# Relative-position attention followed by a gated mixture-of-experts feed-forward layer

A Trainium2 kernel in raw Bass, and a series of changes to it. Each change is traced through the code, then its result is given.

The prologue projects the inputs, splits the queries, keys and position terms into BF16 parts and stores these in DRAM. The attention part then runs 32 units, one per batch and head, as a software pipeline over slots. For each unit the sync engine stores the relative scores `raw` to `ring` in DRAM and reloads them with a row step of `2 * S - 1`, which skews them into `skew`. The tensor engine adds base scores and transposed `skew` blocks in `nat`, the vector engine takes the maxima from it, and transposed scores pass through `Exp` on the scalar engine into `probs`. Explicit semaphores order the engines and the DMAs; two buffers of `skew`, `raw`, `near` and `nat` alternate by unit or tile.

## The inputs

The reference program's inputs, by name, type and shape:

~~~text
L0_attn_x: float32 [2, 1024, 128]
L0_attn_Wq: float32 [128, 128]
L0_attn_bq: float32 [128]
L0_attn_Wk: float32 [128, 128]
L0_attn_bk: float32 [128]
L0_attn_Wv: float32 [128, 128]
L0_attn_bv: float32 [128]
L0_attn_Wo: float32 [128, 128]
L0_attn_bo: float32 [128]
L0_attn_Wpk: float32 [128, 128]
L0_attn_bpk: float32 [128]
L0_attn_Wpq: float32 [128, 128]
L0_attn_bpq: float32 [128]
L0_attn_rel_emb: float32 [128, 128]
L0_ffn_W1: float32 [8, 128, 256]
L0_ffn_b1: float32 [8, 256]
L0_ffn_W3: float32 [8, 128, 256]
L0_ffn_b3: float32 [8, 256]
L0_ffn_W2: float32 [8, 256, 128]
L0_ffn_b2: float32 [8, 128]
L0_ffn_Wg: float32 [128, 8]
L0_ffn_bg: float32 [8]
L0_ffn_Wf: float32 [128, 128]
L0_ffn_bf: float32 [128]
~~~

## The kernel

This version passes the check below. Parts that the changes do not touch are left out, as marked.

~~~python
import concourse.bass as bass
from concourse import mybir
from contextlib import ExitStack
F32 = mybir.dt.float32
BF16 = mybir.dt.bfloat16
F32R = mybir.dt.float32r
ALU = mybir.AluOpType
ACT = mybir.ActivationFunctionType
AX_X = mybir.AxisListType.X
B, T, D = 2, 1024, 128
H, DK = 16, 8
P = 128
NT = T // P
UNITS = B * H
S = 128
HALF = S // 2
ROWS = 48
NEAR = 3 * P
QH = 512
SCALE = 1.0 / 24.0 ** 0.5
LOW = -3.0e38
NE, HID = 8, 256
EPS = 1e-5
B_L, A_L, B_R, A_R, BASE_ROWS, M_ROW, T_ROWS = 48, 51, 54, 57, 60, 64, 66
Q_ORDER, K_ORDER = (0, 0, 0, 1, 1, 2), (0, 1, 2, 0, 1, 0)
SLOTS_BEFORE, SLOTS_AFTER = 2, 2
WARM_UP = 80
# ... lines 28 to 46 left out
def prologue(nc, a, scr, keep):
    ctx = ExitStack()
    with ctx:
        def sb(name, shape, dt=F32):
            return ctx.enter_context(nc.sbuf_tensor(name, shape, dt))
        def sem(name):
            return ctx.enter_context(nc.semaphore(name))
# ... lines 54 to 76 left out
        ps = [ctx.enter_context(nc.psum_tensor(f"pp{i}", [P, QH], F32)) for i in range(8)]
# ... lines 78 to 89 left out
        CHUNKS = [(0, 0), (1, 0), (0, 1), (2, 0), (1, 1)]
        W_T, QK0, POS, QK1, FAR_AT, V_AT, STEPS = 4, 6, 10, 11, 15, 17, 21
        def table_rows(queue, which, order, done):
            for r, part in enumerate(order):
                src = bass.AP(scr["tab"], part * P * 2 * S + which * S, [[2 * S, DK], [DK * 2 * S, H], [1, S]])
                queue.dma_start(keep["tab"][8 * r:8 * r + 8, which, :, :], src).then_inc(done, 16)
        @block.sync
        def _(sp):
# ... lines 98 to 108 left out
            def store_chunk(c):
                which, b = CHUNKS[c]
                sp.wait_ge(split, c + 1)
                if which == 2:
                    sp.dma_start(scr["far"][:], farparts).then_inc(keep["far_stored"], 16)
                    return
                for part in range(3):
# ... lines 116 to 121 left out
            for part in range(3):
                sp.dma_start(scr["tab"][part], posparts[:, part, :]).then_inc(tab_out, 16)
            store_chunk(1)
            sp.wait_ge(tab_out, 48)
# ... lines 126 to 139 left out
        def _(pool):
            nc.gpsimd.memset(turn[:], 0.0).then_inc(turned, 1)
            pool.wait_ge(turned, 1)
            nc.gpsimd.affine_select(out=turn[:], in_=turn[:], compare_op=ALU.not_equal, fill=1.0,
                                    base=-S, pattern=[[1, S]], channel_multiplier=1).then_inc(turned, 1)
            pool.wait_ge(turned, 2)
            nc.gpsimd.affine_select(out=turn[:], in_=turn[:], compare_op=ALU.not_equal, fill=1.0,
                                    base=0, pattern=[[1, S]], channel_multiplier=1).then_inc(turned, 1)
            nc.gpsimd.memset(keep["ident"][:], 0.0).then_inc(masks, 1)
            pool.wait_ge(masks, 1)
            nc.gpsimd.affine_select(out=keep["ident"][:], in_=keep["ident"][:], compare_op=ALU.not_equal, fill=1.0,
                                    base=0, pattern=[[-1, P]], channel_multiplier=1).then_inc(ident_ready, 1)
            nc.gpsimd.memset(zeros[:], 0.0).then_inc(zero_ready, 1)
            pool.dma_start(bv_row[:], a["L0_attn_bv"].partition_broadcast(P)).then_inc(brow_in, 16)
            pool.dma_start(keep["bo_row"][:], a["L0_attn_bo"].partition_broadcast(P)).then_inc(brow_in, 16)
            head_mask(nc, pool, hmask, masks, 1)
            nc.gpsimd.memset(keep["identb"][:], 0.0).then_inc(masks, 1)
            pool.wait_ge(masks, 5)
            nc.gpsimd.affine_select(out=keep["identb"][:], in_=keep["identb"][:], compare_op=ALU.not_equal, fill=1.0,
                                    base=0, pattern=[[-1, P]], channel_multiplier=1).then_inc(masks, 1)
            nc.gpsimd.memset(keep["cmask"][:], 1.0).then_inc(masks, 1)
            pool.wait_ge(masks, 7)
            nc.gpsimd.affine_select(out=keep["cmask"][:], in_=keep["cmask"][:], compare_op=ALU.is_ge, fill=0.0,
                                    base=-S, pattern=[[1, S]], channel_multiplier=1).then_inc(masks, 1)
            nc.gpsimd.memset(keep["pmask"][:], 1.0).then_inc(masks, 1)
            pool.wait_ge(masks, 9)
            for half, bound in ((0, HALF), (1, HALF + S)):
                m = keep["pmask"][half * HALF:(half + 1) * HALF, :]
                nc.gpsimd.affine_select(out=m, in_=m, compare_op=ALU.is_ge, fill=0.0,
                                        base=bound - 1 - half * HALF, pattern=[[-1, S]],
                                        channel_multiplier=-1).then_inc(masks, 1)
                pool.wait_ge(masks, 10 + half)
            nc.gpsimd.memset(zrow, 0.0).then_inc(rows_set, 1)
            nc.gpsimd.memset(keep["kst"][:], 1.0).then_inc(rows_set, 1)
            nc.gpsimd.memset(keep["qst"][:], 1.0).then_inc(rows_set, 1)
            pool.wait_ge(tab_out, 48)
            table_rows(pool, 1, Q_ORDER, tab_in)
            pool.wait_ge(tab_in, 16 * 6)
        @block.tensor
        def _(pe):
            pe.wait_ge(ident_ready, 1)
            step = 0
            def bank():
                if step >= 8:
                    pe.wait_ge(copied, step - 7)
                return ps[step % 8]
# ... lines 186 to 213 left out
            nc.tensor.matmul(o[:, 0:S], wT[:, 3, :], relT[:, 0, :], start=True, stop=True)
            nc.tensor.matmul(o[:, S:2 * S], wT[:, 4, :], relT[:, 1, :], start=True, stop=True).then_inc(pe_bank, 1)
            step += 1
            project(1)
            pe.wait_ge(ends_set, 1)
            pe.wait_ge(copied, FAR_AT)
            for g in range(2):
                o = bank()
                for bb in range(B):
                    for which in range(2):
                        r0 = 4 * H * bb + 2 * H * which
                        last = nc.tensor.matmul(o[r0:r0 + 2 * H, :], ends[:, which, :],
                                                qk[:, which, bb * T + g * QH:bb * T + (g + 1) * QH],
                                                start=True, stop=True)
                last.then_inc(pe_bank, 1)
                step += 1
            for g in range(4):
                o = bank()
                for i in range(4):
                    last = nc.tensor.matmul(o[:, i * P:(i + 1) * P], xT[:, (4 * g + i) * P:(4 * g + i + 1) * P],
                                            wT[:, 2, :], start=True, stop=True)
                last.then_inc(pe_bank, 1)
                step += 1
            assert step == STEPS
        def chunk_src(which, b):
            return far[:] if which == 2 else qk[:, which, b * T:(b + 1) * T]
        def chunk_part(which, b, part):
            return (farparts if which == 2 else parts[which])[:, part, b * T:(b + 1) * T]
        @block.scalar
        def _(act):
            copies = [0]
            def evacuate(step):
                act.wait_ge(pe_bank, step + 1)
                o = ps[step % 8]
                if step < 4:
                    nc.scalar.activation(xT[:, step * QH:(step + 1) * QH], o[:], ACT.Copy).then_inc(copied, 1)
                elif step == 4:
                    nc.scalar.activation(wT[:, 0:4, :].rearrange("p a b -> p (a b)"), o[:], ACT.Copy).then_inc(copied, 1)
# ... lines 252 to 259 left out
                elif step < FAR_AT:
                    bb, i = (0, step - QK0) if step < POS else (1, step - QK1)
                    which, g = i // 2, 2 * bb + i % 2
                    nc.scalar.activation(qk[:, which, g * QH:(g + 1) * QH], o[:], ACT.Identity,
                                         bias=bias[:, which:which + 1]).then_inc(copied, 1)
                else:
                    g = step - FAR_AT
                    nc.scalar.activation(far[:, g * QH:(g + 1) * QH], o[:], ACT.Copy).then_inc(copied, 1)
                copies[0] += 1
            def first(c):
                act.wait_ge(copied, copies[0])
                nc.scalar.activation(chunk_part(*CHUNKS[c], 0), chunk_src(*CHUNKS[c]), ACT.Copy).then_inc(first_part, 1)
            def second(c):
                act.wait_ge(rest_done, c + 1)
                nc.scalar.activation(chunk_part(*CHUNKS[c], 1), rest[:, c % 3, :], ACT.Copy).then_inc(second_part, 1)
# ... lines 275 to 299 left out
        def _(v):
            count = [0]
            def step(ins):
                count[0] += 1
                ins.then_inc(dve, 1)
                v.wait_ge(dve, count[0])
            def rest_parts(src, rem, out, done):
                step(nc.vector.tensor_tensor(rem, src, out[0], ALU.subtract))
                step(nc.vector.tensor_copy(out[1], rem))
                nc.vector.tensor_tensor(out[2], rem, out[1], ALU.subtract).then_inc(done, 1)
# ... lines 310 to 342 left out
            for g in range(4):
                v.wait_ge(pe_bank, V_AT + g + 1)
                nc.vector.tensor_tensor(keep["v"][:, 4 * g:4 * g + 4, :],
                                        ps[(V_AT + g) % 8][:].rearrange("p (t d) -> p t d", d=D),
                                        bv_row[:].unsqueeze(1).to_broadcast([P, 4, D]), ALU.add).then_inc(v_done, 1)
def attention(nc, a, scr, keep):
    ctx = ExitStack()
    with ctx:
        def sb(name, shape, dt=F32):
            return ctx.enter_context(nc.sbuf_tensor(name, shape, dt))
        def sem(name):
            return ctx.enter_context(nc.semaphore(name))
        ident, identb = keep["ident"], keep["identb"]
        tab = keep["tab"]
        qst, kst = ([keep[n][:, i] for i in range(4)] for n in ("qst", "kst"))
# ... lines 358 to 360 left out
        fix = sb("fix", [P, NT, S])
        skew = [sb(f"skew{i}", [P, 2, NT, NEAR]) for i in range(2)]
        near = [sb(f"near{i}", [P, NT, NEAR]) for i in range(2)]
        probs = keep["probs"]
        st = sb("st", [P, NT, 3])
        mx = sb("mx", [P, NT])
        mparts = sb("mparts", [P, 2, NT], BF16)
        mrow = sb("mrow", [2 * NT, P], BF16)
        pvs = [sb(f"pvs{i}", [P, QH]) for i in range(2)]
        m_hat = sb("m_hat", [P, NT])
        csum = sb("csum", [P, NT, DK + 1])
        crec = sb("crec", [P, NT])
        nat = [ctx.enter_context(nc.psum_tensor(f"nat{i}", [P, T], F32)) for i in range(2)]
        tps = [ctx.enter_context(nc.psum_tensor(f"tps{i}", [P, QH], F32)) for i in range(2)]
        pv = ctx.enter_context(nc.psum_tensor("pv", [P, QH], F32))
        misc = ctx.enter_context(nc.psum_tensor("misc", [P, QH], F32))
        misc_b = misc[:].bitcast(BF16)
        zeroed = sem("zeroed")
        raw_in = keep["raw_in"]
        unit_in = [sem(f"unit_in{i}") for i in range(4)]
        v_zero, v_ones, v_set = sem("v_zero"), sem("v_ones"), sem("v_set")
        raw_done, raw_copied = sem("raw_done"), sem("raw_copied")
        fix_done, rel_done, fix_early, rel_early = (sem(n) for n in ("fix_done", "rel_done", "fix_early", "rel_early"))
        skew_out = [sem(f"skew_out{i}") for i in range(2)]
        skew_in = [sem(f"skew_in{i}") for i in range(2)]
        nat_done, near_done, far_done = sem("nat_done"), sem("near_done"), sem("far_done")
        m_step, m_done, mT_done, m_copied, m_rows = (sem(n) for n in ("m_step", "m_done", "mT_done", "m_copied", "m_rows"))
        xb_done = sem("xb_done")
        m_hat_done, sub_done = sem("m_hat_done"), sem("sub_done")
        t_done, exp_done = sem("t_done"), sem("exp_done")
        pv_done, pv_copied = sem("pv_done"), sem("pv_copied")
        finT_done, fin_step, fin_done = sem("finT_done"), sem("fin_step"), sem("fin_done")
        LOADS = 3 + 3 + 2 + 2
        RAW_LOADS = 6
        def near_cols(t):
            return max(0, (t - 1) * P), min(T, (t + 2) * P)
        def far_pieces(t):
            lo, hi = near_cols(t)
            return [(i + 1, c0, c1) for i, (c0, c1) in enumerate(((0, lo), (hi, T))) if c1 > c0]
        FAR = [sum(len(far_pieces(t)) for t in range(n)) for n in range(NT + 1)]
        def slots():
            return range(-SLOTS_BEFORE, UNITS + SLOTS_AFTER)
        def unit(u):
            return 0 <= u < UNITS
        def rel_count(u, kind):
            return 2 * (u - 1) + kind + 1
        def t_tiles(s, t):
            u, i = (s - 1, t - 3) if t >= 3 else (s - 2, t + 5)
            return (u, (2 * i, 2 * i + 1)) if unit(u) else (u, ())
        PV_AT = {5: (1, 0), 7: (1, 1), 1: (2, 2), 3: (2, 3)}
        FIN_AT = 4
        MT_AT = 1
        RAW_AT = {2: 0, 3: 1, 5: 2, 6: 3}
        EARLY = SLOTS_BEFORE
        SUB_AT = {0: (0, 1), 1: (2, 3), 2: (4, 5), 3: (6, 7)}
        block = ctx.enter_context(nc.Block())
        @block.sync
        def _(sp):
            sp.wait_ge(keep["parts_stored"][0], 16 * 6)
            for s in slots():
                u = s + 2
                if u == H:
                    sp.wait_ge(keep["parts_stored"][1], 16 * 6)
                if unit(u) and u > 0:
                    i = u % 2
                    if u >= 2:
                        sp.wait_ge(raw_done, 4 * (u - 1))
                    load_parts(sp, scr["qparts"], u, Q_ORDER, rawq[i], raw_in[i])
                    load_parts(sp, scr["kparts"], u, K_ORDER, rawk[i], raw_in[i])
                u = s + 1
                if u == 0:
                    sp.wait_ge(keep["far_stored"], 16)
                if unit(u):
                    i = u % 4
                    if u >= 4:
                        sp.wait_ge(t_done, 16 * (u - 3))
                    done = unit_in[i]
                    load_parts(sp, scr["qparts"], u, Q_ORDER, qst[i], done)
                    load_parts(sp, scr["kparts"], u, K_ORDER, kst[i], done)
                    for kind, dst in enumerate((qst[i][A_L:A_L + 3], qst[i][A_R:A_R + 3], kst[i][B_L:B_L + 3, 0],
                                                kst[i][B_R:B_R + 3, 1])):
                        row = ((u // H) * 4 + kind) * H + u % H
                        sp.dma_start(dst, bass.AP(scr["far"], row * 3 * T, [[T, 3], [1, T]])).then_inc(done, 16)
                u = s + 1
                if unit(u):
                    i = u % 2
                    ring = i * 2 * NT * P * 2 * S
                    if u >= 2:
                        sp.wait_ge(skew_in[i], 32 * (u // 2))
                    for kind in range(2):
                        if u == 0:
                            sp.wait_ge(rel_early, kind + 1)
                        else:
                            sp.wait_ge(rel_done, rel_count(u, kind))
                        dst = bass.AP(scr["ring"], ring + kind * NT * P * 2 * S, [[2 * S, P], [P * 2 * S, NT], [1, S]])
                        sp.dma_start(dst, raw[i][:, kind, :, :]).then_inc(skew_out[kind], 16)
                    if u >= 2:
                        sp.wait_ge(near_done, NT * (u - 1))
                        sp.wait_ge(nat_done, NT * (u - 1))
                    for kind in range(2):
                        sp.wait_ge(skew_out[kind], 16 * (u + 1))
                        src = bass.AP(scr["ring"], ring + kind * NT * P * 2 * S,
                                      [[2 * S - 1, P], [P * 2 * S, NT], [1, 2 * S]])
                        sp.dma_start(skew[i][:, kind, :, HALF:HALF + 2 * S], src).then_inc(skew_in[i], 16)
        @block.gpsimd
        def _(pool):
            for i in range(2):
                for c in (0, NEAR - HALF):
                    nc.gpsimd.memset(skew[i][:, :, :, c:c + HALF].rearrange("p a t c -> p (a t) c"), 0.0)\
                        .then_inc(zeroed, 1)
            for i in range(2):
                nc.gpsimd.memset(vst[i][:], 0.0).then_inc(v_zero, 1)
            pool.wait_ge(v_zero, 2)
            for i in range(2):
                nc.gpsimd.memset(vst[i][:, :, DK:DK + 1], 1.0).then_inc(v_ones, 1)
            def set_v(u):
                if u >= 2:
                    pool.wait_ge(pv_done, 4 * (u - 1))
                else:
                    pool.wait_ge(v_ones, 2)
                b, h = u // H, u % H
                nc.gpsimd.tensor_copy(vst[u % 2][:, :, 0:DK], keep["v"][:, b * NT:(b + 1) * NT, h * DK:(h + 1) * DK])\
                    .then_inc(v_set, 1)
            for s in slots():
                u = s + 2
                if not unit(u):
                    if unit(s):
                        set_v(s)
                    if s == UNITS:
                        nc.gpsimd.tensor_tensor(keep["xb"][:], keep["xb"][:],
                                                keep["bo_row"][:].unsqueeze(1).to_broadcast([P, B * NT, D]),
                                                ALU.add).then_inc(xb_done, 1)
                    continue
                r = raw[u % 2]
                for kind in range(2):
                    if kind == 1 and unit(s):
                        set_v(s)
                    if u == 0:
                        continue
                    pool.wait_ge(raw_copied, 4 * u + 2 * kind + 2)
                    if rel_count(u, kind) >= 2:
                        pool.wait_ge(rel_done, rel_count(u, kind) - 1)
                    mask, col = ((keep["cmask"], S - 1), (keep["pmask"], 0))[kind]
                    for t in range(NT):
                        last = nc.gpsimd.tensor_scalar(fix[:, t, :], mask[:], r[:, kind, t, col:col + 1], 0.0,
                                                       ALU.mult, ALU.add)
                    last.then_inc(fix_done, 1)
                    pool.wait_ge(fix_done, rel_count(u, kind))
                    nc.gpsimd.tensor_tensor(r[:, kind], r[:, kind], fix[:], ALU.subtract).then_inc(rel_done, 1)
        @block.tensor
        def _(pe):
            def natural(u, t):
                n = NT * u + t
                if n == 0:
                    pe.wait_ge(zeroed, 4)
                    pe.wait_ge(keep["rows_in"], 16 * 3)
                if t == 0:
                    pe.wait_ge(unit_in[u % 4], 16 * LOADS * (u // 4 + 1))
                    if u == 0:
                        for _ in range(WARM_UP):
                            nc.tensor.matmul(nat[0][:, 0:2 * S], identb[:], keep["cmask"][:].bitcast(BF16),
                                             start=True, stop=True)
                    pe.wait_ge(skew_in[u % 2], 32 * (u // 2 + 1))
                if n >= 2:
                    pe.wait_ge(near_done, n - 1)
                    pe.wait_ge(far_done, FAR[NT] * ((n - 2) // NT) + FAR[(n - 2) % NT + 1])
                o, q, k = nat[t % 2], qst[u % 4], kst[u % 4]
                pk = skew[u % 2][:, 1]
                edge = min(t * P + HALF, T)
                started = set()
                for side, c0, c1 in ((0, 0, edge), (1, edge, T)):
                    for b0 in (0, QH):
                        l, r = max(c0, b0), min(c1, b0 + QH)
                        if r > l:
                            nc.tensor.matmul(o[:, l:r], q[0:BASE_ROWS, t * P:(t + 1) * P], k[0:BASE_ROWS, side, l:r],
                                             start=b0 not in started, stop=False, skip_group_check=True)
                            started.add(b0)
                for kt, p1, x0 in ((t - 1, P, 2 * P), (t, P, P), (t + 1, HALF, 0)):
                    if 0 <= kt < NT:
                        c = kt * P
                        last = nc.tensor.matmul(o[:, c:c + p1], pk[0:p1, kt, x0:x0 + P], ident[0:p1, 0:p1],
                                                start=False, stop=True, is_transpose=True, skip_group_check=True)
                last.then_inc(nat_done, 1)
            def transposed(u, n):
                kt, half = n // 2, n % 2
                g = 16 * u + n
                if g >= 2:
                    pe.wait_ge(exp_done, g - 1)
                elif g == 0:
                    pe.wait_ge(raw_copied, 4 * EARLY)
                pe.wait_ge(sub_done, NT * u + min(NT, kt + 2))
                o, q, k = tps[n % 2], qst[u % 4], kst[u % 4]
                G = near[u % 2]
                h0, h1 = half * QH, (half + 1) * QH
                first, last = True, None
                n0, n1 = max(h0, (kt - 1) * P), min(h1, kt * P + P + HALF)
                for side, c0, c1 in ((1, h0, min(h1, (kt - 1) * P)), (0, max(h0, kt * P + P + HALF), h1)):
                    if c1 > c0:
                        last = nc.tensor.matmul(o[:, c0 - h0:c1 - h0], k[0:T_ROWS, side, kt * P:(kt + 1) * P],
                                                q[0:T_ROWS, c0:c1], start=first, stop=False, skip_group_check=True)
                        first = False
                if n1 > n0:
                    for qt, p1, x0 in ((kt - 1, P, 2 * P), (kt, P, P), (kt + 1, HALF, 0)):
                        c = qt * P
                        if h0 <= c < h1 and 0 <= qt < NT:
                            last = nc.tensor.matmul(o[:, c - h0:c - h0 + p1], G[0:p1, qt, x0:x0 + P],
                                                    ident[0:p1, 0:p1], start=first, stop=True,
                                                    is_transpose=True, skip_group_check=True)
                            first = False
                last.then_inc(t_done, 1)
            for s in slots():
                for t in range(NT):
                    if unit(s):
                        natural(s, t)
                    if t == MT_AT and unit(s - 1):
# ... lines 576 to 579 left out
                        elif unit(s - 3):
                            pe.wait_ge(fin_done, s - 2)
                        nc.tensor.transpose(misc_b[0:2 * NT, 0:P], mparts[:].rearrange("p a t -> p (a t)"), identb[:])\
                            .then_inc(mT_done, 1)
                    u, tiles = t_tiles(s, t)
# ... lines 585 to 588 left out
                    if t in PV_AT:
                        lag, g = PV_AT[t]
                        u = s - lag
                        if unit(u):
# ... lines 593 to 597 left out
                            for j in range(4):
                                last = nc.tensor.matmul(pv[32 * j:32 * j + 32, :], vst[u % 2][:, 2 * g + j // 2, :],
                                                        probs[:, 4 * g + j, :], start=g == 0, stop=g == 3)
                            last.then_inc(pv_done, 1)
                    if t == FIN_AT and unit(s - 2):
# ... lines 603 to 606 left out
                        elif unit(s - 1):
                            pe.wait_ge(m_copied, s)
                        else:
                            pe.wait_ge(fin_done, u)
                        for i in range(4):
                            last = nc.tensor.transpose(misc[:, i * P:(i + 1) * P], pvs[u % 2][:, i * P:(i + 1) * P], ident[:])
                        last.then_inc(finT_done, 1)
                    if t in RAW_AT and unit(s + 2):
                        u, r = s + 2, RAW_AT[t]
                        kind, half = r // 2, r % 2
                        if r == 0:
                            pe.wait_ge(raw_in[u % 2], 16 * RAW_LOADS * (u // 2 + 1))
                        bank = (misc, tps[0], tps[1], pv)[r] if u < EARLY else misc
                        if u < EARLY:
                            if u >= 1:
# ... lines 622 to 624 left out
                        elif r == 2 and unit(s - 2):
                            pe.wait_ge(fin_done, s - 1)
                        else:
                            pe.wait_ge(raw_copied, 4 * u + r)
                        for i in range(4):
                            tt = 4 * half + i
                            lhs = (rawq, rawk)[kind][u % 2][:, tt * P:(tt + 1) * P]
                            last = nc.tensor.matmul(bank[:, i * P:(i + 1) * P], lhs, tab[:, kind, u % H, :],
                                                    start=True, stop=True)
                        last.then_inc(raw_done, 1)
        @block.scalar
        def _(act):
            for s in slots():
                for t in range(NT):
                    u, tiles = t_tiles(s, t)
                    for n in tiles:
                        g = 16 * u + n
                        act.wait_ge(t_done, g + 1)
                        if g == 0:
                            for b in range(B):
                                act.wait_ge(keep["parts_stored"][b], 16 * 6)
                            act.wait_ge(keep["far_stored"], 16)
                            act.wait_ge(keep["rows_in"], 16 * 3)
                        if u >= 1:
                            act.wait_ge(pv_done, 4 * (u - 1) + n // 4 + 1)
                        nc.scalar.activation(probs[:, n, :], tps[n % 2][:], ACT.Exp, scale=SCALE).then_inc(exp_done, 1)
                    if t == MT_AT and unit(s - 1):
                        u = s - 1
                        act.wait_ge(mT_done, u + 1)
                        if u >= 1:
                            act.wait_ge(m_rows, 16 * u)
                        nc.scalar.activation(mrow[:], misc_b[0:2 * NT, 0:P], ACT.Copy).then_inc(m_copied, 1)
                        act.wait_ge(m_copied, u + 1)
                        act.dma_start(qst[u % 4][M_ROW:T_ROWS, :].rearrange("r (t c) -> r t c", c=P), mrow[:])\
                            .then_inc(m_rows, 16)
                    if t == 3 and unit(s - 2):
                        u = s - 2
                        act.wait_ge(pv_done, 4 * u + 4)
                        if u >= 2:
                            act.wait_ge(finT_done, u - 1)
                        nc.scalar.activation(pvs[u % 2][:], pv[:], ACT.Copy).then_inc(pv_copied, 1)
                    if t in RAW_AT and unit(s + 2):
                        u, r = s + 2, RAW_AT[t]
                        kind, half = r // 2, r % 2
                        act.wait_ge(raw_done, 4 * u + r + 1)
                        if u >= 2:
                            act.wait_ge(skew_out[kind], 16 * (u - 1))
                        bank = (misc, tps[0], tps[1], pv)[r] if u < EARLY else misc
                        nc.scalar.activation(raw[u % 2][:, kind, 4 * half:4 * half + 4, :].rearrange("p t s -> p (t s)"),
                                             bank[:], ACT.Copy).then_inc(raw_copied, 1)
        @block.vector
        def _(v):
# ... lines 677 to 690 left out
            def m_wait(ins):
                steps[0] += 1
                ins.then_inc(m_step, 1)
                v.wait_ge(m_step, steps[0])
            def finish(u):
                v.wait_ge(finT_done, u + 1)
                nc.vector.tensor_reduce(csum[:].rearrange("p (h t) n -> p h t n", h=2),
                                        misc[:].rearrange("p (t r h n) -> p h t n r", t=4, r=2, h=2)[:, :, :, 0:DK + 1, :],
                                        AX_X, ALU.add).then_inc(fin_step, 1)
                v.wait_ge(fin_step, 2 * u + 1)
                nc.vector.reciprocal(crec[:], csum[:, :, DK]).then_inc(fin_step, 1)
# ... lines 702 to 706 left out
            for s in slots():
                for t in range(NT):
                    if unit(s):
                        u = s
                        v.wait_ge(nat_done, NT * u + t + 1)
                        if t in (0, NT // 2) and u >= 2:
                            v.wait_ge(t_done, 16 * (u - 2) + (10 if t == 0 else 16))
                        if t == 0 and u == 0:
                            v.wait_ge(zeroed, 4)
                        if t == 0 and u >= 1:
                            v.wait_ge(m_step, steps[0])
# ... lines 718 to 729 left out
                    if t in SUB_AT and unit(s - 1):
# ... lines 731 to 733 left out
                        for i in SUB_AT[t]:
                            lo, hi = near_cols(i)
                            g = near[u % 2][:, i, lo - (i - 1) * P:hi - (i - 1) * P]
                            nc.vector.tensor_scalar(g, g, m_hat[:, i:i + 1], None, ALU.add).then_inc(sub_done, 1)
                if unit(s):
                    v.wait_ge(near_done, NT * (s + 1))
# ... lines 740 to 747 left out
                    v.wait_ge(m_done, s + 1)
                    nc.vector.tensor_tensor(m_hat[:], mparts[:, 0, :], mparts[:, 1, :], ALU.add).then_inc(m_hat_done, 1)
def ffn(nc, a, keep, out):
    ctx = ExitStack()
    NTOK = B * NT
    GROUPS = NTOK // 4
    GATE = 5
    FIRST_DOWN = GATE + 8
    HS = FIRST_DOWN + 2
    with ctx:
        def sb(name, shape, dt=F32):
            return ctx.enter_context(nc.sbuf_tensor(name, shape, dt))
        def sem(name):
            return ctx.enter_context(nc.semaphore(name))
# ... lines 762 to 797 left out
        ps = [ctx.enter_context(nc.psum_tensor(f"pf{i}", [P, QH], F32)) for i in range(8)]
        UP = 5
        DOWN, SIDE = (5, 6), 7
# ... lines 801 to 812 left out
        PER_GROUP = 2 * NE
        LAST = len(units) - 1
# ... lines 815 to 819 left out
        ENTRY = {(g, e): k for k, (g, e, _) in enumerate(entries)}
        NEXT_X1 = {0: 1, 2: 2, 3: 3}
        MIXT_AT, FINAL_AT, OUT_AT = PER_GROUP + 7, PER_GROUP + 9, PER_GROUP + 10
        ROOTS_AT = LAST - 4
        @block.sync
        def _(sp):
            w1v, w3v = (a["L0_ffn_" + n].rearrange("e d h -> d e h") for n in ("W1", "W3"))
            sp.dma_start(w3[:, 0:2], w3v[:, 0:2]).then_inc(w_first, 16)
            sp.dma_start(w1[:, 0:2], w1v[:, 0:2]).then_inc(w_first, 16)
            with nc.allow_non_contiguous_dma(reason="bias columns"):
                sp.dma_start(b3[:], a["L0_ffn_b3"].rearrange("e (c p) -> p e c", p=P)).then_inc(b_up, 16)
                sp.dma_start(b1[:], a["L0_ffn_b1"].rearrange("e (c p) -> p e c", p=P)).then_inc(b_up, 16)
            sp.dma_start(wg[:], a["L0_ffn_Wg"]).then_inc(w_gate, 16)
            sp.dma_start(bg[:], a["L0_ffn_bg"].partition_broadcast(P)).then_inc(w_gate, 16)
            sp.dma_start(w3[:, 2:NE], w3v[:, 2:NE]).then_inc(w_rest, 16)
            sp.dma_start(w1[:, 2:NE], w1v[:, 2:NE]).then_inc(w_rest, 16)
            sp.dma_start(w2[:], a["L0_ffn_W2"].rearrange("e (c p) o -> p e c o", p=P)).then_inc(w2_in, 16)
            for i in range(NTOK):
                sp.dma_start(b2rep[i * NE:(i + 1) * NE, :], a["L0_ffn_b2"]).then_inc(b2_in, 16)
            sp.dma_start(wf[:], a["L0_ffn_Wf"]).then_inc(wf_in, 16)
            sp.dma_start(bf[:], a["L0_ffn_bf"].partition_broadcast(P)).then_inc(wf_in, 16)
            ov = out.rearrange("b (t p) d -> p (b t) d", p=P)
            for g in range(GROUPS):
                if g < GROUPS - 1:
                    sp.wait_ge(od_first, 4 * g + 4)
                else:
                    sp.wait_ge(od_last, 4)
                sp.dma_start(ov[:, 4 * g:4 * g + 4, :], y[:, 4 * g:4 * g + 4, :]).then_inc(stored, 16)
            sp.wait_ge(stored, 16 * GROUPS)
        @block.gpsimd
        def _(pool):
            nc.gpsimd.memset(epsc[:], EPS).then_inc(mk, 1)
            head_mask(nc, pool, tile_mask, mk, 1)
            nc.gpsimd.memset(later[:], 1.0).then_inc(mk, 1)
            pool.wait_ge(mk, 5)
            nc.gpsimd.affine_select(out=later[:], in_=later[:], compare_op=ALU.is_ge, fill=0.0, base=-1,
                                    pattern=[[-1, NE], [1, NE]], channel_multiplier=0).then_inc(mk, 1)
            def low(c):
                pool.wait_ge(w_hi_done, 2 * c + 2)
                for lo, hi, w in ((w3_lo, w3_hi, w3), (w1_lo, w1_hi, w1)):
                    nc.gpsimd.tensor_tensor(lo[:, 2 * c:2 * c + 2], w[:, 2 * c:2 * c + 2], hi[:, 2 * c:2 * c + 2],
                                            ALU.subtract).then_inc(w_lo_done, 1)
            pool.wait_ge(w_first, 32)
            low(0)
            pool.wait_ge(w_rest, 32)
            for c in (1, 2, 3):
                low(c)
            for g in range(1, GROUPS):
                pool.wait_ge(x1T_c, g + 1)
                nc.gpsimd.tensor_tensor(x_lo[:, 4 * g:4 * g + 4, :], xT[:, 4 * g:4 * g + 4, :],
                                        x_hi[:, 4 * g:4 * g + 4, :], ALU.subtract).then_inc(x_lo_rest, 1)
            pool.wait_ge(b2_in, 16 * NTOK)
            for i in range(NTOK):
                nc.gpsimd.tensor_scalar(b2diag[:, i, :], b2rep[:], tile_mask[:, i:i + 1], 0.0, ALU.mult, ALU.add)\
                    .then_inc(bd, 1)
            pool.wait_ge(wf_in, 32)
            pool.wait_ge(x1_done, 4 * GROUPS)
            pool.wait_ge(x1T, GROUPS)
            nc.gpsimd.tensor_tensor(x1[:], x1[:], bf[:].unsqueeze(1).to_broadcast([P, NTOK, D]), ALU.add)\
                .then_inc(x1_bf, 1)
            for g in range(GROUPS - 1):
                pool.wait_ge(rr2, g + 1)
                for i in range(4 * g, 4 * g + 4):
                    nc.gpsimd.tensor_scalar(y[:, i, :], y[:, i, :], mv[:, i, 0:1], rstd[:, i:i + 1],
                                            ALU.subtract, ALU.mult).then_inc(od_first, 1)
        @block.tensor
        def _(pe):
            def transposes(g, src, bank, done):
                for i in range(4):
                    last = nc.tensor.transpose(ps[bank][:, i * P:(i + 1) * P], src[:, 4 * g + i, :], ident[:])
# ... lines 890 to 911 left out
            def mixed_back(g, bank):
                pe.wait_ge(mixed, 4 * (ENTRY[g, NE - 1] + 1))
                transposes(g, acc, bank, mixT)
# ... lines 915 to 932 left out
            for n, (g, e, c) in enumerate(units):
# ... lines 934 to 940 left out
                for j, w_h, w_l in ((2 * n, w3_hi, w3_lo), (2 * n + 1, w1_hi, w1_lo)):
# ... lines 942 to 949 left out
                    if n == 0:
                        pe.wait_ge(x_lo_first, 1)
                    nc.tensor.matmul(o[:], w_h[:, e, cols], x_l, start=False, stop=True).then_inc(up, 1)
                if n in NEXT_X1:
                    m = NEXT_X1[n]
# ... lines 955 to 967 left out
                if n == FIRST_DOWN:
                    pe.wait_ge(gwd, 1)
                    nc.tensor.transpose(ps[SIDE][:, 0:P], gw[:].rearrange("p t e -> p (t e)"), ident[:]).then_inc(gwTd, 1)
                if n == entries[ENTRY[0, NE]][2]:
                    pe.wait_ge(gwTc, 1)
# ... lines 973 to 990 left out
            def copy_group(g, bank, done):
                nc.scalar.activation(xT[:, 4 * g:4 * g + 4, :].rearrange("p t d -> p (t d)"), ps[bank][:], ACT.Copy)\
                    .then_inc(done, 1)
# ... lines 994 to 1059 left out
        def _(v):
# ... lines 1061 to 1072 left out
            def one_over(g, roots, done):
                v.wait_ge(roots, g + 1)
                nc.vector.reciprocal(rstd[:, 4 * g:4 * g + 4], rstd[:, 4 * g:4 * g + 4]).then_inc(done, 1)
            def residual(g):
                v.wait_ge(proj, g + 1)
                nc.vector.tensor_tensor(y[:, 4 * g:4 * g + 4, :].rearrange("p t d -> p (t d)"), ps[4 + g][:],
                                        keep["xb"][:, 4 * g:4 * g + 4, :].rearrange("p t d -> p (t d)"),
                                        ALU.add).then_inc(yadd, 1)
                v.wait_ge(yadd, g + 1)
                norm_stats(g, rs)
            def mix(k):
# ... lines 1084 to 1088 left out
                if e == NE:
                    whole = acc[:, 4 * g:4 * g + 4, :].rearrange("p t d -> p (t d)")
                    nc.vector.tensor_tensor(whole, o[:], whole, ALU.add).then_inc(mixed, 4)
                    return
                for i in range(4):
# ... lines 1094 to 1097 left out
                    else:
                        nc.vector.scalar_tensor_tensor(out=acc[:, tt, :], in0=o[:, i * P:(i + 1) * P],
                                                       scalar=gw[:, tt, e:e + 1], in1=acc[:, tt, :],
                                                       op0=ALU.mult, op1=ALU.add).then_inc(mixed, 1)
            def output_stats(g, bank):
                v.wait_ge(fin, g + 1)
                if g == 0:
                    v.wait_ge(x1_bf, 1)
                nc.vector.tensor_tensor(y[:, 4 * g:4 * g + 4, :].rearrange("p t d -> p (t d)"), ps[bank][:],
                                        x1[:, 4 * g:4 * g + 4, :].rearrange("p t d -> p (t d)"), ALU.add).then_inc(fy, 1)
                v.wait_ge(fy, g + 1)
                norm_stats(g, rs2)
# ... lines 1110 to 1128 left out
            for n, (g, e, c) in enumerate(units):
# ... lines 1130 to 1133 left out
                nc.vector.scalar_tensor_tensor(out=hg[n % 2][:], in0=ps[(2 * n + 1) % UP][:], scalar=b1[:, e, c:c + 1],
                                               in1=h3b[n % 2][:], op0=ALU.add, op1=ALU.mult).then_inc(hgd, 1)
                if n in (0, 1):
                    first_norm(2 + n)
                if n == GATE:
                    v.wait_ge(lg, 1)
                    nc.vector.tensor_tensor(logit[:], ps[SIDE][:, 0:NTOK * NE].rearrange("p (t e) -> p t e", e=NE),
                                            bg[:].unsqueeze(1).to_broadcast([P, NTOK, NE]), ALU.add).then_inc(lgc, 1)
                    v.wait_ge(lgc, 1)
                    step(nc.vector.tensor_reduce(gmax[:], logit[:], AX_X, ALU.max))
# ... lines 1144 to 1182 left out
NAMES = ["L0_attn_x", "L0_attn_Wq", "L0_attn_bq", "L0_attn_Wk", "L0_attn_bk", "L0_attn_Wv", "L0_attn_bv",
# ... lines 1184 to 1186 left out
def build(nc, a, out):
    scr = {
        "qparts": nc.dram_tensor("qparts", [UNITS, 3, DK, T], BF16, kind="Internal"),
        "kparts": nc.dram_tensor("kparts", [UNITS, 3, DK, T], BF16, kind="Internal"),
        "far": nc.dram_tensor("far_rows", [P, 3, T], BF16, kind="Internal"),
        "tab": nc.dram_tensor("pos_parts", [3, P, 2 * S], BF16, kind="Internal"),
        "ring": nc.dram_tensor("skew_ring", [2, 2, NT * P, 2 * S], F32, kind="Internal"),
    }
    ctx = ExitStack()
    with ctx:
        keep = {}
        for name, shape, dt in (("ident", [P, P], F32), ("identb", [P, P], BF16), ("cmask", [P, S], F32),
# ... lines 1199 to 1202 left out
            keep[name] = ctx.enter_context(nc.sbuf_tensor(name, shape, dt))
        keep["probs"] = ctx.enter_context(nc.sbuf_tensor("probs", [P, 16, QH], F32))
        stacks = ExitStack()
        with stacks:
            keep["tab"] = stacks.enter_context(nc.sbuf_tensor("tab", [ROWS, 2, H, S], BF16))
            keep["qst"] = stacks.enter_context(nc.sbuf_tensor("qst", [T_ROWS, 4, T], BF16))
            keep["kst"] = stacks.enter_context(nc.sbuf_tensor("kst", [T_ROWS, 4, 2, T], BF16))
            for name in ("rawq", "rawk"):
                keep[name] = [stacks.enter_context(nc.sbuf_tensor(f"{name}{i}", [ROWS, T], BF16)) for i in range(2)]
            keep["parts_stored"] = [stacks.enter_context(nc.semaphore(f"parts_stored{b}")) for b in range(B)]
            keep["far_stored"] = stacks.enter_context(nc.semaphore("far_stored"))
            keep["rows_in"] = stacks.enter_context(nc.semaphore("rows_in"))
            keep["raw_in"] = [stacks.enter_context(nc.semaphore(f"raw_in{i}")) for i in range(2)]
# ... lines 1216 to 1218 left out
def kernel(**inputs):
# ... lines 1220 to 1224 left out
    for name in NAMES:
        x = np.ascontiguousarray(inputs[name])
        arrays[f"in_{name}"] = x
        args[name] = nc.dram_tensor(f"in_{name}", x.shape, mybir.dt.from_np(x.dtype), kind="ExternalInput").ap()
    out = nc.dram_tensor("out_0_dram", (B, T, D), F32, kind="ExternalOutput").ap()
# ... lines 1230 to 1232 left out
~~~

## The check

Each version is built for the chip and then run in the instruction-level simulator with its race detector on. The run must end, and the outputs must be finite and agree with the reference within bounds. A version can fail by a data race (a PSUM bank conflict among them), a semaphore race, a deadlock, NaN or inf, wrong values, a read of memory that it has not written, or a refusal by the build. The simulator fills memory that was never written with NaN and refuses most reads of bytes that still belong to an earlier tile.

## Change 1, to the kernel above

~~~diff
--- before.py
+++ after.py
@@ -392,6 +392,7 @@
         finT_done, fin_step, fin_done = sem("finT_done"), sem("fin_step"), sem("fin_done")
         LOADS = 3 + 3 + 2 + 2
         RAW_LOADS = 6
+        SKEW_LOADS = 4
         def near_cols(t):
             return max(0, (t - 1) * P), min(T, (t + 2) * P)
         def far_pieces(t):
@@ -446,7 +447,7 @@
                     i = u % 2
                     ring = i * 2 * NT * P * 2 * S
                     if u >= 2:
-                        sp.wait_ge(skew_in[i], 32 * (u // 2))
+                        sp.wait_ge(skew_in[i], SKEW_LOADS * 16 * (u // 2))
                     for kind in range(2):
                         if u == 0:
                             sp.wait_ge(rel_early, kind + 1)
@@ -457,16 +458,20 @@
                     if u >= 2:
                         sp.wait_ge(near_done, NT * (u - 1))
                         sp.wait_ge(nat_done, NT * (u - 1))
+                    else:
+                        sp.wait_ge(zeroed, 2 * u + 2)
                     for kind in range(2):
                         sp.wait_ge(skew_out[kind], 16 * (u + 1))
-                        src = bass.AP(scr["ring"], ring + kind * NT * P * 2 * S,
-                                      [[2 * S - 1, P], [P * 2 * S, NT], [1, 2 * S]])
-                        sp.dma_start(skew[i][:, kind, :, HALF:HALF + 2 * S], src).then_inc(skew_in[i], 16)
+                        for p0 in (0, HALF):
+                            src = bass.AP(scr["ring"], ring + kind * NT * P * 2 * S + p0 * (2 * S - 1) + p0,
+                                          [[2 * S - 1, HALF], [P * 2 * S, NT], [1, S + HALF]])
+                            sp.dma_start(skew[i][p0:p0 + HALF, kind, :, HALF + p0:2 * HALF + p0 + S], src)\
+                                .then_inc(skew_in[i], 16)
         @block.gpsimd
         def _(pool):
             for i in range(2):
-                for c in (0, NEAR - HALF):
-                    nc.gpsimd.memset(skew[i][:, :, :, c:c + HALF].rearrange("p a t c -> p (a t) c"), 0.0)\
+                for c in (0, 2 * S):
+                    nc.gpsimd.memset(skew[i][:, :, :, c:c + S].rearrange("p a t c -> p (a t) c"), 0.0)\
                         .then_inc(zeroed, 1)
             for i in range(2):
                 nc.gpsimd.memset(vst[i][:], 0.0).then_inc(v_zero, 1)
@@ -520,7 +525,7 @@
                         for _ in range(WARM_UP):
                             nc.tensor.matmul(nat[0][:, 0:2 * S], identb[:], keep["cmask"][:].bitcast(BF16),
                                              start=True, stop=True)
-                    pe.wait_ge(skew_in[u % 2], 32 * (u // 2 + 1))
+                    pe.wait_ge(skew_in[u % 2], SKEW_LOADS * 16 * (u // 2 + 1))
                 if n >= 2:
                     pe.wait_ge(near_done, n - 1)
                     pe.wait_ge(far_done, FAR[NT] * ((n - 2) // NT) + FAR[(n - 2) % NT + 1])
~~~

The change splits each load of `skew` into two half-partition loads of 192 columns, widens the zero fills, adds a wait on `zeroed`, and counts `skew_in` with `SKEW_LOADS`. Two things are to be checked: whether every element of `skew` that `natural` reads holds the value the full-width load gave it, and whether the waits on `zeroed` order each zero fill before the loads that overlap it.

The full-width load puts element j - p of ring row p in column 64 + j of partition p; for j < p it takes the tail of row p - 1. Stores to `ring` write only `[1, S]` of each 256-element row, so the band on partition p is columns 64 + p to 191 + p, and the rest is padding that must add zero. A half load starts at element 0 of row `p0` and at column 64 + `p0`, so element j - p still lands in column 64 + j. The loads cover columns 64–255 on partitions 0–63 (band ends at 254) and 128–319 on the others (band ends at 318). The fills cover 0–127 and 256–383, so nothing is missing.

Fills and loads now overlap. Pool fills `skew[0]` twice, then `skew[1]` twice. The Trainium skill (GPSIMD Engine Reference) has each core finish its share before starting the next instruction, so `zeroed` counts in order. `sp.wait_ge(zeroed, 2 * u + 2)` asks 2 before unit 0's loads and 4 before unit 1's; later units follow on the same stream. Four loads add 64, matching `SKEW_LOADS * 16`.

Verdict: it passes the check.

Result: the version passed the check.

## Change 2, to the kernel above

~~~diff
--- before.py
+++ after.py
@@ -459,9 +459,11 @@
                         sp.wait_ge(nat_done, NT * (u - 1))
                     for kind in range(2):
                         sp.wait_ge(skew_out[kind], 16 * (u + 1))
-                        src = bass.AP(scr["ring"], ring + kind * NT * P * 2 * S,
-                                      [[2 * S - 1, P], [P * 2 * S, NT], [1, 2 * S]])
-                        sp.dma_start(skew[i][:, kind, :, HALF:HALF + 2 * S], src).then_inc(skew_in[i], 16)
+                        for p0 in (0, HALF):
+                            src = bass.AP(scr["ring"], ring + kind * NT * P * 2 * S + p0 * (2 * S - 1) + p0,
+                                          [[2 * S - 1, HALF], [P * 2 * S, NT], [1, S + HALF]])
+                            sp.dma_start(skew[i][p0:p0 + HALF, kind, :, HALF + p0:2 * HALF + p0 + S], src)\
+                                .then_inc(skew_in[i], 16)
         @block.gpsimd
         def _(pool):
             for i in range(2):
~~~

The change replaces each full-width load of `skew` by two loads, one per partition half and 192 columns wide, each adding 16 to `skew_in`. Two things are to be checked: whether the waits on `skew_in` cover all the loads of a unit, and whether every column of `skew` that is read has been written by a load or by the zero fills.

Each load ends in `.then_inc(skew_in[i], 16)`, and a unit now has four: two halves for each kind. Unit 0 therefore adds 64 to `skew_in[0]`. The sync engine issues both loads of kind 0, waits on `skew_out[1]`, and only then issues both of kind 1. `natural` still waits with `pe.wait_ge(skew_in[u % 2], 32 * (u // 2 + 1))`, which is 32 for unit 0. Any 32 of the 64 increments meet it, so two loads suffice. The transposes behind it read `pk = skew[u % 2][:, 1]`, the kind loaded last. For unit 2 the count is 64, which unit 0 alone has supplied. The wait does not determine which loads have landed: a semaphore race, and a real one on a chip.

The loads write columns 64–255 on partitions 0–63 and 128–319 on partitions 64–127. The memsets still write columns 0–63 and 320–383. Columns 256–319 of the lower half and 64–127 of the upper half are written by nothing. That second fault is met only by the reads that stand behind the ambiguous wait, so the wait comes first.

Verdict: it fails with a semaphore race.

Result: the version failed with a semaphore race.

~~~text
SemaphoreRace: PE (I-2297) waits for semaphore $144 skew_in0 >= 32, which can be met by SP (I-400) (incremented it to 16), SP (I-401) (incremented it to 32) and also by SP (I-403) (incremented it to 48), SP (I-404) (incremented it to 64): on hardware the wait may pass after either.
~~~

## Change 3, on top of change 1

~~~diff
--- before.py
+++ after.py
@@ -525,7 +525,7 @@
                         for _ in range(WARM_UP):
                             nc.tensor.matmul(nat[0][:, 0:2 * S], identb[:], keep["cmask"][:].bitcast(BF16),
                                              start=True, stop=True)
-                    pe.wait_ge(skew_in[u % 2], SKEW_LOADS * 16 * (u // 2 + 1))
+                    pe.wait_ge(skew_in[u % 2], 32 * (u // 2 + 1))
                 if n >= 2:
                     pe.wait_ge(near_done, n - 1)
                     pe.wait_ge(far_done, FAR[NT] * ((n - 2) // NT) + FAR[(n - 2) % NT + 1])
~~~

The change sets the wait on `skew_in` in `natural` to `32 * (u // 2 + 1)`, while the sync engine keeps issuing four loads per unit. Two things are to be checked: whether the wait in `natural` passes only after all four loads of unit `u` have landed in `skew`, and whether the later readers of `skew` are ordered after those loads.

The loop over `kind` and `p0` issues four loads per unit, each with `.then_inc(skew_in[i], 16)`, so unit 0 brings `skew_in[0]` to 64. `natural(0, 0)` waits for `32 * (u // 2 + 1)`, which is 32. Any two loads' worth of increments meets that, whether from the pair of kind 0 or with increments of the pair of kind 1. The sync engine issues kind 1 last, behind its own wait on `skew_out[1]`, and kind 1 is what `pk = skew[u % 2][:, 1]` reads. For unit 2 the wait asks for 64, the amount unit 0 already left there, so it waits for no load of unit 2 at all.

The later readers in `natural` are the transposes of tiles 1 to 7 of the unit. The wait on `skew_in` stands under `if t == 0:`, so the transposes of tiles 1 and 2 have no other order against the loads. `nat_done` is incremented by those transposes, so an engine waiting on it inherits no more. The wait can be met by different loads of one unit, which is a semaphore race, and on a chip the transposes could read a stale half.

Verdict: it fails with a semaphore race.

Result: the version failed with a semaphore race.

~~~text
SemaphoreRace: PE (I-2299) waits for semaphore $144 skew_in0 >= 32, which can be met by SP (I-401) (incremented it to 16), SP (I-402) (incremented it to 32) and also by SP (I-404) (incremented it to 48), SP (I-405) (incremented it to 64): on hardware the wait may pass after either.
~~~

## Change 4, on top of change 1

~~~diff
--- before.py
+++ after.py
@@ -447,7 +447,7 @@
                     i = u % 2
                     ring = i * 2 * NT * P * 2 * S
                     if u >= 2:
-                        sp.wait_ge(skew_in[i], SKEW_LOADS * 16 * (u // 2))
+                        sp.wait_ge(skew_in[i], 32 * (u // 2))
                     for kind in range(2):
                         if u == 0:
                             sp.wait_ge(rel_early, kind + 1)
~~~

The change sets the sync engine's wait on `skew_in`, ahead of the stores to `ring`, to `32 * (u // 2)`, while each unit still adds 64. Two things are to be checked: whether the loads of unit `u - 2` have finished reading `ring` before the stores of unit `u` overwrite it, and whether the loads into `skew[i]` still follow the last reads of its earlier contents.

Unit u - 1's two stores to `ring` are issued on the sync queue after unit u - 2's four loads, and the sync engine waits for both stores' full `skew_out` counts before it moves on to unit u. The stores span 128 partitions and the loads 64, so each runs on 16 DMA engines. The Trainium skill (DMA: Bandwidth & Descriptors) says a semaphore increment lands only after every earlier write from its DMA engine, across its queues. Those full counts therefore mean that the loads of unit u - 2 and all their increments have landed. At u = 2 the wait asks 32 while `skew_in[0]` already stands at 64; no subset of increments decides it, and the reads of `ring` are over. The stores of unit u also wait for `rel_done`, which stands behind raw matmuls that the tensor engine issues after `natural(u - 2, 0)` has waited for the full count of unit u - 2.

Between stores and loads stand `sp.wait_ge(near_done, NT * (u - 1))` and `sp.wait_ge(nat_done, NT * (u - 1))`. `nat_done` rises by 8 per unit, and the vector engine expects `NT * (s + 1)` of `near_done` after unit s, so both counts close unit u - 2. Units 0 and 1 wait for `zeroed` at 2 and 4. `natural` still asks for 64 per unit.

Verdict: it passes the check.

Result: the version passed the check.

## Change 5, to the kernel above

~~~diff
--- before.py
+++ after.py
@@ -527,19 +527,24 @@
                 o, q, k = nat[t % 2], qst[u % 4], kst[u % 4]
                 pk = skew[u % 2][:, 1]
                 edge = min(t * P + HALF, T)
-                started = set()
+                jobs = []
                 for side, c0, c1 in ((0, 0, edge), (1, edge, T)):
                     for b0 in (0, QH):
                         l, r = max(c0, b0), min(c1, b0 + QH)
                         if r > l:
-                            nc.tensor.matmul(o[:, l:r], q[0:BASE_ROWS, t * P:(t + 1) * P], k[0:BASE_ROWS, side, l:r],
-                                             start=b0 not in started, stop=False, skip_group_check=True)
-                            started.add(b0)
+                            jobs.append((b0, l, lambda st_, l=l, r=r, side=side: nc.tensor.matmul(
+                                o[:, l:r], q[0:BASE_ROWS, t * P:(t + 1) * P], k[0:BASE_ROWS, side, l:r],
+                                start=st_, stop=False, skip_group_check=True)))
                 for kt, p1, x0 in ((t - 1, P, 2 * P), (t, P, P), (t + 1, HALF, 0)):
                     if 0 <= kt < NT:
                         c = kt * P
-                        last = nc.tensor.matmul(o[:, c:c + p1], pk[0:p1, kt, x0:x0 + P], ident[0:p1, 0:p1],
-                                                start=False, stop=True, is_transpose=True, skip_group_check=True)
+                        jobs.append((c // QH * QH, c, lambda st_, kt=kt, p1=p1, x0=x0, c=c: nc.tensor.matmul(
+                            o[:, c:c + p1], pk[0:p1, kt, x0:x0 + P], ident[0:p1, 0:p1],
+                            start=False, stop=True, is_transpose=True, skip_group_check=True)))
+                seen = set()
+                for b0, _, job in jobs:
+                    last = job(b0 not in seen)
+                    seen.add(b0)
                 last.then_inc(nat_done, 1)
             def transposed(u, n):
                 kt, half = n // 2, n % 2
~~~

The change makes `natural` collect its base matmuls and transposes in `jobs` and issue them in one loop, with `seen` supplying the start flag. Two things are to be checked: whether each lambda runs with the column bounds, side and tile of its own loop pass, and whether in each bank of `nat` exactly the first matmul issued carries `start=True`, ahead of the transposes.

Each base lambda takes `l=l, r=r, side=side` as defaults, and each transpose lambda takes `kt=kt, p1=p1, x0=x0, c=c`, so these values are fixed when the entry is appended. Of the remaining names, `o`, `q`, `k`, `pk` and `t` are set once per call of `natural` and the rest do not change, and all lambdas run inside that call. Every job therefore works on its own bounds and on the tile of this call.

The list holds the base jobs first and the transposes after them, and the loop runs it in order. `job(b0 not in seen)` is evaluated before `seen.add(b0)`. For t = 3, `edge` is 448 and the base jobs are 0–448, 448–512 and 512–1024, with start True, False, True. For t = 7, `edge` is 960, and 0–512, 512–960 and 960–1024 get True, True, False. The base ranges always cover 0 to 1024, so both banks are started before a transpose, which ignores `st_` and keeps `start=False`. The last job is always a transpose, since `kt = t` is in range, and it carries `nat_done`. The tensor engine receives the same instructions in the same order.

Verdict: it passes the check.

Result: the version passed the check.
